# A change to a kernel

A Trainium2 kernel in raw Bass. Each change is traced through the code before it is run; then its result is given, and at the end why.

## The inputs

From the reference program:

~~~python
kernel_name = 'mk_conv_preact_d2_conv_nchw256_8bf67e'
~~~

The reference program's inputs, by name, type and shape:

~~~text
x: float32 [8, 256, 64, 64]
L0_conv_w_off: float32 [27, 256, 3, 3]
L0_conv_b_off: float32 [27]
L0_conv_w_conv: float32 [256, 2304]
L1_conv_g1: float32 [1, 256, 1, 1]
L1_conv_mem_kv: float32 [2, 4, 32, 4]
L1_conv_w_qkv: float32 [384, 256]
L1_conv_w_out: float32 [256, 128]
L1_conv_b_out: float32 [256]
L1_conv_g2: float32 [1, 256, 1, 1]
~~~

## The kernel

This version passes the check below. Parts that the changes do not touch are left out, as marked.

~~~python
from collections import namedtuple
from contextlib import ExitStack
import concourse.bass as bass
import numpy as np
from concourse import mybir
NI, C, H, W = 8, 256, 64, 64
HW = H * W
P = 128
NH = C // P
KK = 9
R = 3
QR, QC = 8, 16
# ... lines 13 to 19 left out
NB = H // PR
# ... lines 21 to 25 left out
TAPS = [(0, 1), (2, 3), (4, 5), (6, 7), (8,)]
NF = len(TAPS)
NJ = MB * NT
NS = 3
XR = H + R
PADR = H + 2
SX, SA = 16.0, 16.0
SW = 256.0
HEADS, DH = 4, 32
HID = HEADS * DH
MEM = 4
CH = 512
NC = HW // CH
RC = CH // W
UP = 256
NU = HW // UP
AHEAD = 4
# ... lines 43 to 49 stand in the diff
    t = {}
    t["ident16"] = np.eye(P, dtype=np.float16)
    t["ident32"] = np.eye(P, dtype=np.float32)
    t["ones32"] = np.ones((P, P), np.float32)
    per = C // 32
    t["group_mean"] = ((p[:, None] // per == p[None] // per) / per).astype(np.float32)
    t["head_mask"] = (p[:, None] // DH == p[None] // DH).astype(np.float32)
    sel = np.zeros((P, 2, P), np.float32)
    for j in range(4):
        for k in range(KK):
            for e in range(NE):
                sel[32 * j + k, 0, k * NE + e] = 1
                sel[32 * j + 2 * KK + k, 1, k * NE + e] = 1
            sel[32 * j + KK + k, 0, 64 + k] = 1
            sel[32 * j + k, 0, 96 + k] = 1
    t["spread"] = sel
    sy = np.zeros((P, KK, PR, P), np.float16)
# ... lines 67 to 93 left out
TABLES = ["ident16", "ident32", "ones32", "group_mean", "head_mask", "spread", "pick_y", "pick_x",
# ... lines 95 to 106 left out
def deform_attention(nc, ctx, ni, dram, out):
# ... lines 108 to 119 left out
    wt = sb("wt", [P, KK * NH, 2, C], f16)
    wofft = sb("wofft", [P, KK * NH, 2, 32], f16)
    wqkvt = sb("wqkvt", [P, NH, 3 * HID], f32)
    woutt = sb("woutt", [P, C], f32)
    ident16 = sb("ident16", [P, P], f16)
    ident32 = sb("ident32", [P, P], f32)
# ... lines 126 to 146 left out
    bout = sb("bout", [P, C], f32)
# ... lines 148 to 155 left out
    c1 = sb("c1", [P, 7, NB], f32)
    c2 = sb("c2", [P, 8, 16], f32)
    work = sb("work", [P, 29696], f32)
    def carve(at, n, dt):
        m = n if dt == f32 else n // 2
        v = work[:, at:at + m]
        return v if dt == f32 else v.bitcast(dt)
    xt = carve(0, 2 * NT * 512, f16).rearrange("p (u t c) -> p u t c", u=2, t=NT)
    A_AT = (3072, 9472)
    a_hl = [[carve(A_AT[n] + 1152 * s, KK * MP, f16).rearrange("p (k n) -> p k n", k=KK) for s in range(2)]
            for n in range(2)]
    off_hl = [carve(5376 + CH // 2 * n, CH, f16) for n in range(2)]
    offs = carve(17408, HW, f32)
    t_abs = carve(11776, 512, f32)
    a_full = carve(12288, 512, f32)
    NSB = NH * MB * KK * RP
    S = [[carve(12800 + 2304 * (2 * n + s), NSB, f16).rearrange("p (h u k n) -> p h u k n", h=NH, u=MB, k=KK)
          for s in range(2)] for n in range(2)]
    xs = [carve(22016 + NH * XW * n, NH * XW, f32).rearrange("p (h n) -> p h n", h=NH) for n in range(2)]
    xp = [carve(24576 + NH * XW * n, 2 * NH * XW, f16).rearrange("p (s h n) -> p s h n", s=2, h=NH) for n in range(2)]
    stage = [carve(27136 + 512 * n, 1024, f16) for n in range(2)]
    r_hat, r_sig, r_d = (carve(28160 + CH * n, CH, f32) for n in range(3))
    far_py, far_px, far_m, far_hx, far_t, far_a = (carve(9472 + GK * P * n, GK * P, f32) for n in range(6))
    far_hl = [carve(9472 + 6 * GK * P + GK * P // 2 * n, GK * P, f16) for n in range(2)]
    kv = carve(9472, NB * (2 * HID + 1), f32).rearrange("p (t e) -> p t e", e=2 * HID + 1)
    q_soft = carve(17696, HW, f32)
    an = [carve(at, 1024, f32).rearrange("p (h n) -> p h n", h=NH) for at in (21792, 22816)]
# ... lines 183 to 189 stand in the diff
    kred = carve(28576, 128, f32)
    kdiag = carve(28704, 128, f32)
    ctxn = carve(28832, 128, f32)
    ctxt = carve(28960, 128, f32)
    m2 = carve(29088, 256, f32)
    ekm = carve(29344, 8, f32)
    ekmt = carve(29352, 128, f32)
    wc_raw = x[:, :, :].rearrange("p h n -> p (h n)")[:, 0:NH * KK * C].rearrange("p (h n) -> p h n", h=NH)
    wc_hl = [carve(9472 + 2304 * n, 4608, f16).rearrange("p (h n) -> p h n", h=NH) for n in range(2)]
    wo_raw = x[:, :, :].rearrange("p h n -> p (h n)")[:, 4608:4608 + KK * C]
    wo_hl = [carve(14080 + 1152 * n, KK * C, f16) for n in range(2)]
    wq_raw = work[:, 0:3 * C].rearrange("p (a c) -> p a c", a=3)
    wu_raw = work[:, 1024:1024 + NH * HID].rearrange("p (a c) -> p a c", a=NH)
    bank = [ctx.enter_context(nc.psum_tensor(f"bank{n}", [P, 512], f32)) for n in range(8)]
    xtd = nc.dram_tensor("xt_scratch", (ni * XR + R, W, 2 * C), f16, kind="Internal").ap()
    S_ = {}
    def s(name):
        if name not in S_:
            S_[name] = sem(name)
        return S_[name]
# ... lines 210 to 216 stand in the diff
    BANK_F0, BANK_F1 = 6, 7
    BANK_U, BANK_T = (5, 6), 7
    BANK_FAR = (0, 1, 6)
    NWT = KK * NH * 4 // 8
    N_CONST = 22
    NWO = 5
    def stand(eng):
        eng.sem_inc(s(f"stood_{eng.engine.name}"), 1)
    def some_far(eng):
        eng.wait_ge(s("far_flag_ready"), 1)
        stand(eng)
        return eng.value_load(far_flag[0:1, 0:1], min_val=0, max_val=1) > 0
    def chunk_steps(plan, g):
        return [(c, g - plan.at - plan.space * c) for c in range(NC) if 0 <= g - plan.at - plan.space * c <= LAST_STEP]
    def front_end(plan):
        return plan.at + plan.space * (NC - 1) + LAST_STEP
    def statistics_at(plan, g):
# ... lines 234 to 240 left out
    def _(sp):
        for name, tile in (("ident16", ident16), ("ident32", ident32), ("ones32", ones32),
# ... lines 243 to 245 left out
            full = tile[tuple(slice(None) for _ in tile.shape)]
# ... lines 247 to 258 left out
        sp.dma_start(bout[:, :], dram["L1_conv_b_out"].rearrange("(o n) -> o n", o=1).to_broadcast([P, C])
# ... lines 260 to 264 left out
        for n in range(ni + 1):
            sp.dma_start(xtd[XR * n:XR * n + R, :, :].rearrange("r (a w) c -> (r a) (w c)", a=32),
                         vhat[0:R * 32, 0:2 * W * C // 32]).then_inc(s("zero_rows"), 16)
# ... lines 268 to 307 left out
        def front_alone(n, image):
            for g in range(front_end(ALONE) + 1):
                front(n, image, g, ALONE)
            scratch_written(n)
            stand(sp)
        sp.wait_ge(s("prepared"), 1)
        sp.wait_ge(s("zero_rows"), 16 * (ni + 1))
        front_alone(0, 0)
        for u in range(2):
            source_tiles(0, 0, u)
        for c in range(NC):
            load(0, c)
        def output(i, image, c):
            sp.wait_ge(s("y_ready"), i * NU + (c + 1) * (CH // UP) + OPEN)
            if i is not image:
                stand(sp)
            sp.dma_start(out[image].rearrange("h p n -> p h n")[:, :, c * CH:(c + 1) * CH],
                         x[:, :, c * CH:(c + 1) * CH]).then_inc(s(f"y_out{c}"), 16)
        def macros(i):
            last = i == ni - 1
            for g in range(NM * NJ + 1):
# ... lines 329 to 335 stand in the diff
                            load(i, c)
                for u, n in ((1, m), (0, m + 1)):
                    if j == NT * (1 - u) and 1 <= n <= (NM - 1 if last else NM):
                        sp.wait_ge(s("sampled"), (i * NM + n) * NJ + (u + 1) * NT)
                        if n == NM:
                            scratch_written(i + 1)
                        source_tiles(i + n // NM, n % NM, u)
                if not last:
                    n = i + 1
                    front(n, n, g, INLINE)
        for i in range(ni):
            macros(i)
        for c in range(NC):
            output(ni - 1, ni - 1, c)
        with sp.If(some_far(sp)):
            with sp.Fori(0, ni) as k:
                i = sp.snap(k + ni, min_val=ni, max_val=2 * ni)
# ... lines 353 to 369 left out
    def _(pool):
# ... lines 371 to 373 left out
        for name in OPENED2:
# ... lines 375 to 402 left out
    def gn_sums(layer, d, n):
# ... lines 404 to 410 left out
        d.inc(nc.vector.tensor_tensor(g[:, 1, :], mv[layer][:, :, 0], mv[layer][:, :, 0], ALU.mult))
        d.wait()
        nc.vector.tensor_tensor(g[:, 1, :], g[:, 1, :], mv[layer][:, :, 1], ALU.add).then_inc(s(f"gn_sums{layer}"), 1)
    def gn_variance(layer, d, n, means):
# ... lines 415 to 418 left out
        d.inc(nc.vector.tensor_tensor(g[:, 4, :], g[:, 2, :], g[:, 2, :], ALU.mult))
# ... lines 420 to 423 left out
    def gn_scale(layer, d, n):
# ... lines 425 to 428 left out
        d.inc(nc.vector.tensor_tensor(g[:, 7, :], g[:, 6, :], g[:, 6, :], ALU.mult))
        d.wait()
        d.inc(nc.vector.tensor_tensor(g[:, 7, :], g[:, 7, :], g[:, 4, :], ALU.mult))
        d.wait()
        d.inc(nc.vector.tensor_scalar(g[:, 7, :], g[:, 7, :], -0.5, 1.5, ALU.mult, ALU.add))
        d.wait()
        sc = SX if layer == 0 else 1.0
        d.inc(nc.vector.scalar_tensor_tensor(g[:, 9, :], g[:, 6, :], sc, g[:, 7, :], ALU.mult, ALU.mult))
        d.wait()
        d.inc(nc.vector.scalar_tensor_tensor(g[:, 10, :], g[:, 2, :], -1.0, g[:, 9, :], ALU.mult, ALU.mult))
# ... lines 439 to 441 left out
    def _(dve):
        d = Count(dve, s("dve_prep"))
        def scale_of(n, rows, raw, back):
# ... lines 445 to 452 left out
            d.inc(nc.vector.tensor_scalar(wall[:, n, 3:4], wall[:, n, 1:2], back, None, ALU.mult))
            d.wait()
            d.inc(nc.vector.tensor_scalar(wall[:, n, 2:3], wall[:, n, 2:3], SW, None, ALU.mult))
            d.wait()
        dve.wait_ge(s("wc_in"), 16)
        scale_of(0, slice(0, P), wc_raw, 1.0 / (SW * SX * SA))
        d.inc(nc.vector.tensor_scalar(wc_raw, wc_raw, wall[:, 0, 2:3], None, ALU.mult))
# ... lines 460 to 464 left out
        scale_of(1, slice(0, P), wo_raw, 1.0 / (SW * SX))
# ... lines 466 to 468 left out
        d.inc(nc.vector.tensor_scalar(wo_raw, wo_raw, wall[:, 1, 2:3], None, ALU.mult))
# ... lines 470 to 483 left out
        for a in range(3):
            for h in range(NH):
                n = a * NH + h
                dve.wait_ge(s("wa_ready"), n + 1)
                nc.vector.tensor_scalar(wqkvt[:, h, a * P:(a + 1) * P], bank[2 + n % 2][:, 0:P], g1[:, h:h + 1],
                                        float(C) ** 0.5, ALU.mult, ALU.mult).then_inc(s("wa_copied"), 1)
# ... lines 490 to 501 left out
        d.inc(nc.vector.tensor_scalar(bias_r[:, 1:2], bias_r[:, 1:2], 0.5, None, ALU.mult))
        d.inc(nc.vector.tensor_scalar(boff_half[:, :], boff_all[:, :], 0.5, None, ALU.mult))
# ... lines 504 to 508 left out
        ocn = Count(dve, s("dve_oc"))
# ... lines 510 to 514 left out
        def inside(c):
            return slice(W if c == 0 else 0, XW - W if c == NC - 1 else XW)
        def normalize(n, c):
            dve.wait_ge(s(f"xs_in{c % 2}"), (n * NC + (NC + c) // 2 + 1) * 16)
            for h in range(NH):
                v = xs[c % 2][:, h, inside(c)]
                nc.vector.tensor_scalar(v, v, gst[0][:, 9, h:h + 1], gst[0][:, 10, h:h + 1], ALU.mult,
                                        ALU.add).then_inc(s("xn_ready"), 1)
        def low_part(n, c, h):
            dve.wait_ge(s("xn_hi"), (n * NC + c) * NH + h + 1)
            hi, lo = (xp[c % 2][:, part, h, inside(c)] for part in range(2))
            if h == 0 and c in (0, NC - 1):
                edge = slice(0, W) if c == 0 else slice(XW - W, XW)
# ... lines 528 to 534 left out
        def offset_step(n, c, k):
            cols = slice(c * CH, (c + 1) * CH)
            if k == 10:
# ... lines 538 to 542 left out
                nc.vector.tensor_scalar(r_d[64:105, :], r_d[64:105, :], -8.0, SX, ALU.max, ALU.mult).then_inc(s("r_read"), 1)
# ... lines 544 to 550 left out
            if k == 12:
# ... lines 552 to 556 left out
                rd.inc(nc.vector.scalar_tensor_tensor(r_hat[0:63, :], r_sig[0:63, :], 1.0, r_hat[0:63, :], ALU.add,
                                                      ALU.mult))
# ... lines 559 to 567 left out
        def front(n, g, plan):
# ... lines 569 to 578 left out
            for c, k in chunk_steps(plan, g):
# ... lines 580 to 585 left out
                if k == 8 and isinstance(n, int):
                    dve.wait_ge(s("off_copied"), n * NC + c + 1)
                    nc.vector.scalar_tensor_tensor(off_hl[1], bank[BANK_F1][:, :], wall[:, 1, 3:4], off_hl[0], ALU.mult,
# ... lines 589 to 597 left out
        def coefficients(q, f):
            n = MP * len(TAPS[f])
            dve.wait_ge(s("a_lo"), q + OPEN)
            dve.wait_ge(s("hx_read"), q + 1 + 2)
            dve.wait_ge(s("hy_ready"), q + 1)
            nc.vector.scalar_tensor_tensor(a_full[:, 0:n], t_abs[:, 0:n], 1.0, bank[BANK_HY][:, 0:n],
                                           ALU.subtract, ALU.mult).then_inc(s("a_full"), 1)
        def coefficients_low(q, par, f):
# ... lines 606 to 608 left out
            nc.vector.scalar_tensor_tensor(lo, a_full[:, 0:n], 0.0, hi, ALU.max, ALU.subtract).then_inc(s("a_lo"), 1)
        def front_alone(n):
            for g in range(front_end(ALONE) + 1):
                front(n, g, ALONE)
# ... lines 613 to 620 left out
        def add_conv(i, m):
            dve.wait_ge(s("conv_done"), i * NM + m + 1 + 2)
            for h in range(NH):
                v = x[:, h, ds(m * MP, MP)]
                ins = nc.vector.scalar_tensor_tensor(v, bank[BANK_O][:, h * MP:(h + 1) * MP], wall[:, 0, 3:4], v,
                                                     ALU.mult, ALU.add)
            ins.then_inc(s("x1_ready"), 1)
            dve.wait_ge(s("x1_ready"), i * NM + m + 1 + OPEN)
            for h in range(NH):
                ins = nc.vector.bn_stats(st[1][:, h, ds(m, 1), :], x[:, h, ds(m * MP, MP)])
            ins.then_inc(s("st1_ready"), 1)
        O_STEPS = 2
        def output_step(i, n):
            if n < NU:
                at = i * NU + n
                cs = slice(2 * (n % 8), 2 * (n % 8) + 2)
                ocn.at(at * O_STEPS)
                dve.wait_ge(s("o_sqrt"), at + 1 + 2)
                ocn.inc(nc.vector.tensor_scalar(c1[:, 4, cs], c1[:, 3, cs], 1e-12 / float(C) ** 0.5, None, ALU.max))
# ... lines 640 to 653 stand in the diff
                    ins = nc.vector.scalar_tensor_tensor(v, bank[BANK_T][:, h * UP:(h + 1) * UP], g2[:, h:h + 1], v,
                                                         ALU.mult, ALU.add)
                ins.then_inc(s("y_ready"), 1)
        def macros(i):
            last = i == ni - 1
            if i > 0:
                for n in range(AHEAD):
                    output_step(i - 1, n)
            for g in range(NM * NJ):
                m, j = divmod(g, NJ)
                f, par = j // 2, m % 2
                if f < NF and (m + 1 < NM or not last):
                    if j % 2 == 0:
                        coefficients(group_of(i, m + 1) + f, f)
# ... lines 668 to 674 stand in the diff
                if i == ni - 2 and g == front_end(INLINE) + 1:
                    farthest()
                if i == ni - 2 and g == front_end(INLINE) + 4:
                    flag()
                if m >= 1 and j == NJ - 1:
                    if m % 2 == 1:
                        dve.wait_ge(s(f"x_in{m // 2}"), (i + 1) * 16)
                    add_conv(i, m - 1)
            add_conv(i, NM - 1)
        def far_image(i, far):
            def far_group(m, n, o):
                g = o // MB
                dve.wait_ge(s("far_spread"), n + 1)
                for k in range(GK):
                    cols = slice(k * P, (k + 1) * P)
                    for b, dst, ch in ((0, far_py, g * GK + k), (1, far_px, KK + g * GK + k)):
                        ins = nc.vector.scalar_tensor_tensor(dst[:, cols], bank[BANK_FAR[b]][:, cols], boff_all[:, ch:ch + 1],
# ... lines 692 to 694 left out
                nc.vector.scalar_tensor_tensor(far_hx, far_m, 1.0, far_hx, ALU.add, ALU.mult).then_inc(s("far_hx_ready"), 1)
                dve.wait_ge(s("far_hx_ready"), n + 1)
                stand(dve)
                with dve.Fori(0, NB) as q:
# ... lines 699 to 701 left out
                    nc.vector.tensor_tensor(far_a, far_t, far_hx, ALU.mult).then_inc(s("far_a"), 1)
# ... lines 703 to 724 left out
        def layer1(i):
# ... lines 726 to 731 left out
            def normalized(n):
                if n >= 2:
                    dve.wait_ge(s("qkv_tile"), i * NB + 4 * (n - 1))
                for h in range(NH):
                    ins = nc.vector.tensor_scalar(an[n % 2][:, h, :], x[:, h, n * CH:(n + 1) * CH], gst[1][:, 9, h:h + 1],
                                                  gst[1][:, 10, h:h + 1], ALU.mult, ALU.add)
                ins.then_inc(s("an_ready"), 1)
            def summed(n):
                u = n % 2
                dve.wait_ge(s(f"sq_ready{u}"), i * (NC // 2) + n // 2 + 1 + OPEN)
                nc.vector.tensor_tensor(sq[u][:, 0, :], sq[u][:, 0, :], sq[u][:, 1, :], ALU.add).then_inc(s("sq_added"), 1)
            OD_STEPS = 1 + NC + 2
            def inverse_norm(n):
                cs = slice(4 * n, 4 * n + 4)
                od.at(i * OD_STEPS + 1 + n)
                dve.wait_ge(s("norm_sqrt"), i * NC + n + 1)
                od.inc(nc.vector.tensor_scalar(c1[:, 1, cs], c1[:, 0, cs], 1e-12, None, ALU.max))
                od.wait()
                nc.vector.reciprocal(c1[:, 2, cs], c1[:, 1, cs]).then_inc(s("rnorm"), 1)
# ... lines 751 to 780 left out
            def softened(n):
# ... lines 782 to 791 left out
                nc.vector.tensor_tensor(query(n), query(n), wide(rs), ALU.mult).then_inc(s("q_ready"), 1)
# ... lines 793 to 803 left out
            kd.inc(nc.vector.tensor_scalar(c2[:, 6, 3:4], c2[:, 6, 2:3], -1.0, None, ALU.mult))
            kd.wait()
            nc.vector.tensor_scalar(kdiag, ident32[:, :], c2[:, 6, 2:3], None, ALU.mult).then_inc(s("kdiag_ready"), 1)
# ... lines 807 to 820 left out
            dve.wait_ge(s("ctx_ready"), i + 1)
            od.at(i * OD_STEPS + 1 + NC)
            od.inc(nc.vector.reciprocal(c2[:, 6, 4:5], bank[7][:, HID:HID + 1]))
            od.wait()
            od.inc(nc.vector.tensor_scalar(ctxn, bank[7][:, 0:HID], c2[:, 6, 4:5], float(DH) ** -0.5, ALU.mult, ALU.mult))
            od.wait()
            nc.vector.tensor_tensor(ctxn, ctxn, head_mask[:, :], ALU.mult).then_inc(s("ctxn_ready"), 1)
            dve.wait_ge(s("ctx_t"), i + 1)
            nc.vector.tensor_copy(ctxt, bank[6][:, 0:P]).then_inc(s("ctxt_ready"), 1)
            dve.wait_ge(s("m2_psum"), i + 1)
            nc.vector.scalar_tensor_tensor(m2, bout[:, :], 1.0 / HEADS, bank[6][:, 0:C], ALU.mult,
                                           ALU.add).then_inc(s("m2_ready"), 1)
        dve.wait_ge(s("zero_rows"), 16 * (ni + 1))
        front_alone(0)
        for f in range(NF):
            coefficients(f, f)
            coefficients_low(f, 0, f)
# ... lines 838 to 844 stand in the diff
                i = dve.snap(k + ni, min_val=ni, max_val=2 * ni)
# ... lines 846 to 852 stand in the diff
        act.wait_ge(s("prepared"), 1)
        act.wait_ge(s("const_in"), 16 * N_CONST)
        ra = Count(act, s("act_r"))
        def high_part(n, c):
            act.wait_ge(s("off_ready"), n * NC + c - 2 + 1 + 2)
            v = slice(W if c == 0 else 0, XW - W if c == NC - 1 else XW)
            for h in range(NH):
                act.wait_ge(s("xn_ready"), (n * NC + c) * NH + h + 1)
                nc.scalar.activation(xp[c % 2][:, 0, h, v], xs[c % 2][:, h, v], ACT.Copy).then_inc(s("xn_hi"), 1)
        def front(n, g, plan):
            if g == plan.at - 3:
                act.wait_ge(s("gn_var0"), n + 1)
                nc.scalar.activation(gst[0][:, 5, :], gst[0][:, 4, :], ACT.Sqrt).then_inc(s("gn_sqrt0"), 1)
            for c, k in chunk_steps(plan, g):
                at = n * NC + c
                if k == 1:
                    high_part(n, c)
                if k == 5:
                    act.wait_ge(s("xt_ready0"), at + 1)
                    act.wait_ge(s("xt_out0"), at * 16 + OPEN)
                    nc.scalar.activation(stage[0], bank[BANK_F0][:, :].bitcast(f16), ACT.Copy).then_inc(s("xt_copied0"), 1)
                if k == 7:
                    act.wait_ge(s("off_ready"), at + 1 + 2)
                    nc.scalar.activation(off_hl[0] if isinstance(n, int) else offs[:, c * CH:(c + 1) * CH],
                                         bank[BANK_F1][:, :], ACT.Copy, scale=wall[:, 1, 3:4]).then_inc(s("off_copied"), 1)
                if k == 10:
# ... lines 879 to 881 left out
                    ra.inc(nc.scalar.activation(r_sig[0:63, :], bank[BANK_F1][0:63, :], ACT.Tanh, bias=bias_r[0:63, 1:2],
                                                scale=0.5))
                    ra.inc(nc.scalar.activation(r_hat[0:63, :], bank[BANK_F0][0:63, :], ACT.Abs, bias=bias_r[0:63, 0:1]))
                if k == 11:
                    ra.at(at * 2 + 2)
                    ra.wait()
                    nc.scalar.activation(r_hat[0:63, :], r_hat[0:63, :], ACT.Relu, bias=SA / 2,
                                         scale=-SA / 2).then_inc(s("r_act"), 1)
        def distance(q, f):
            n = MP * len(TAPS[f])
            act.wait_ge(s("hx_ready"), q + 1)
            act.wait_ge(s("a_full"), q - 1 + 1 + 2)
            nc.scalar.activation(t_abs[:, 0:n], bank[BANK_HX][:, 0:n], ACT.Abs, bias=small[:, 0:1],
                                 scale=1.0 / SX).then_inc(s("hx_read"), 1)
        def coefficients_high(q, par, f):
            act.wait_ge(s("a_full"), q + 1 + 2)
            hi = a_hl[par][0][:, TAPS[f][0]:TAPS[f][-1] + 1, :].rearrange("p k n -> p (k n)")
            nc.scalar.activation(hi, a_full[:, 0:MP * len(TAPS[f])], ACT.Relu).then_inc(s("a_hi"), 1)
        def front_alone(n):
            for g in range(front_end(ALONE) + 1):
                front(n, g, ALONE)
        def sampled_high(tau, par, j):
            u, t = j // NT, j % NT
            a, e = COLS[t]
            act.wait_ge(s("sampled"), tau + 1 + NJ)
            src = bank[BANK_S[j % NS]][:, 0:NH * KK * PR * (e - a)].rearrange("p (h k n) -> p h k n", h=NH, n=e - a)
# ... lines 908 to 926 stand in the diff
                for n in range(AHEAD):
                    output_unit(i - 1, n)
            for g in range(NM * NJ):
                m, j = divmod(g, NJ)
                f, par = j // 2, m % 2
                if j == 0:
                    act.wait_ge(s("conv_done"), i * NM + m - 1 + 2)
                if f < NF and (m + 1 < NM or not last):
                    if j % 2 == 0:
                        distance(group_of(i, m + 1) + f, f)
# ... lines 937 to 943 stand in the diff
        def far_image(i, far):
            def far_group(m, n, o):
                g = o // MB
                act.wait_ge(s("far_spread"), n + 1)
                for k in range(GK):
                    cols = slice(k * P, (k + 1) * P)
                    ch = 2 * KK + g * GK + k
                    nc.scalar.activation(far_m[:, cols], bank[BANK_FAR[2]][:, cols], ACT.Tanh, bias=boff_half[:, ch:ch + 1], scale=0.5)
                act.wait_ge(s("far_coords"), n + 1)
                nc.scalar.activation(far_px, far_px, ACT.Abs).then_inc(s("far_px_abs"), 1)
                act.wait_ge(s("far_px_abs"), n + 1)
                nc.scalar.activation(far_hx, far_px, ACT.Relu, bias=SA / 2, scale=-SA / 2).then_inc(s("far_hat"), 1)
                with act.Fori(0, NB) as q:
                    t = n * NB + q
                    act.wait_ge(s("far_a"), t + OPEN)
                    nc.scalar.activation(far_t, far_py, ACT.Abs, bias=far_rows[:, ds(MB * m + o % MB + NB - 1 - q, 1)]
                                         ).then_inc(s("far_py_abs"), 1)
                    act.wait_ge(s("far_py_abs"), t + 1)
                    nc.scalar.activation(far_t, far_t, ACT.Relu, bias=1.0, scale=-1.0).then_inc(s("far_hy"), 1)
            def far_high(n, o):
                u, g = o % MB, o // MB
                act.wait_ge(s("far_sampled"), n + 1)
                for h in range(NH):
                    src = bank[BANK_S[h]][:, 0:GK * P].rearrange("p (k n) -> p k n", k=GK)
                    ins = nc.scalar.activation(S[0][0][:, h, u, g * GK:(g + 1) * GK, :], src, ACT.Copy)
                ins.then_inc(s("far_s_hi"), 1)
            def far_macro(m):
                for o in range(NO):
                    far_group(m, (far * NM + m) * NO + o, o)
                    if o == 0:
                        act.wait_ge(s("conv_done"), i * NM + m + 2)
# ... lines 975 to 977 left out
        def layer1(i):
# ... lines 979 to 981 left out
            nc.scalar.activation(gst[1][:, 5, :], gst[1][:, 4, :], ACT.Sqrt).then_inc(s("gn_sqrt1"), 1)
            act.wait_ge(s("dve_gn1"), (i + 1) * GN_STEPS)
            def squares(n):
                u = n % 2
                act.wait_ge(s(f"sq_used{u}"), i * (NC // 2) + n // 2 + OPEN)
                for h in range(NH):
                    ins = nc.scalar.activation(sq[u][:, h, :], x[:, h, n * CH:(n + 1) * CH], ACT.Square,
                                               bias=gst[1][:, 10, h:h + 1], scale=gst[1][:, 9, h:h + 1])
                ins.then_inc(s(f"sq_ready{u}"), 1)
            def root(n):
                act.wait_ge(s(f"sq_used{n % 2}"), i * (NC // 2) + n // 2 + 1 + OPEN)
                nc.scalar.activation(c1[:, 0, 4 * n:4 * n + 4], bank[6 + n % 2][:, 0:4], ACT.Sqrt).then_inc(s("norm_sqrt"), 1)
# ... lines 994 to 996 left out
            for n in range(NC):
# ... lines 998 to 1000 left out
                for t in range(4):
                    ti = 4 * n + t
                    act.wait_ge(s("qkv_tile"), i * NB + ti + 1)
                    nc.scalar.activation(q_soft[:, ti * HID:(ti + 1) * HID], bank[t][:, 0:HID], ACT.Copy,
                                         scale=c1[:, 2, ti:ti + 1])
                    nc.scalar.activation(kv[:, ti, 0:2 * HID], bank[t][:, HID:3 * HID], ACT.Copy,
                                         scale=c1[:, 2, ti:ti + 1]).then_inc(s("tile_copied"), 1)
# ... lines 1008 to 1014 left out
                q_exponential(n)
            act.wait_ge(s("kdiag_ready"), i + 1)
            nc.scalar.activation(ekm[:, 0:MEM], memk[:, :], ACT.Exp, bias=c2[:, 6, 3:4]).then_inc(s("ekm_ready"), 1)
            for n in range(NC):
                u = n % 2
                act.wait_ge(s("k_shifted"), i * NC + n + 1)
                act.wait_ge(s(f"ctx_done{u}"), i * (NC // 2) + n // 2 + OPEN)
                nc.scalar.activation(ek[u], ekx[u], ACT.Exp).then_inc(s(f"ek_ready{u}"), 1)
                if n + 3 < NC:
                    q_exponential(n + 3)
                act.wait_ge(s("q_t"), i * NC + n + 1)
                nc.scalar.activation(q_soft[:, n * CH:(n + 1) * CH], bank[4 + n % 2][:, :],
                                     ACT.Copy).then_inc(s("q_t_copied"), 1)
        front_alone(0)
        for f in range(NF):
            distance(f, f)
            coefficients_high(f, 0, f)
# ... lines 1032 to 1038 stand in the diff
                i = act.snap(k + ni, min_val=ni, max_val=2 * ni)
# ... lines 1040 to 1046 stand in the diff
        mm = nc.tensor.matmul
        pe.wait_ge(s("const_in"), 16 * N_CONST)
        pe.wait_ge(s("wc_split"), 1)
        for e in range(NWT):
            if e >= 2:
                pe.wait_ge(s("wt_copied"), e - 1)
            b = bank[e % 2][:, :].bitcast(f16)
            for n in range(8):
                k, half, part, oh = (2 * e + n // 4) // NH, (2 * e + n // 4) % NH, n // 2 % 2, n % 2
                c0 = k * C + half * P
                ins = nc.tensor.transpose(b[:, n * P:(n + 1) * P], wc_hl[part][:, oh, c0:c0 + P], ident16[:, :])
            ins.then_inc(s("wt_ready"), 1)
        pe.wait_ge(s("wo_split"), 1)
        for e in range(NWO):
            pe.wait_ge(s("wt_copied"), NWT + e - 1)
            b = bank[(NWT + e) % 2][:, :].bitcast(f16)
            for n in range(min(8, 2 * KK * NH - 8 * e)):
                kh, part = (8 * e + n) // 2, n % 2
                tap, half = kh // NH, kh % NH
                c0 = tap * C + half * P
# ... lines 1067 to 1069 left out
        for n in range(9):
# ... lines 1071 to 1078 left out
            nc.tensor.transpose(bank[2 + n % 2][0:src.shape[1], 0:P], src, ident32[:, :]).then_inc(s("wa_ready"), 1)
        pe.wait_ge(s("wa_copied"), 8)
        mm(bank[3][:, 0:1], spread[0:27, 0, :], boff[:, :], start=True, stop=True)
        mm(bank[3][:, 1:2], spread[0:27, 1, :], boff[:, :], start=True, stop=True).then_inc(s("bias_rows"), 1)
# ... lines 1083 to 1096 left out
        def offsets(n, c, r0, r1):
            for r in range(r0, r1):
                for a, b in PASSES:
                    for j in range(4):
                        e = 4 * r + j
                        if e < KK * NH:
# ... lines 1103 to 1107 left out
                            ins = mm(dst[:, :, a0:a1], wofft[:, e, a, :], src[:, :, a0 + dx:a1 + dx],
                                     start=e < 4 and (a, b) == (0, 0), stop=e + 4 >= KK * NH and (a, b) == PASSES[-1],
                                     skip_group_check=True)
            if r1 == -(-KK * NH // 4):
                ins.then_inc(s("off_ready"), 1)
        def spread_out(n, c):
# ... lines 1114 to 1117 left out
            for e, b in enumerate((BANK_F0, BANK_F1)):
                if isinstance(n, int):
                    for part in range(2):
                        ins = mm(bank[b][:, :], spread16[:, e, :], off_hl[part], start=part == 0, stop=part == 1)
                else:
                    ins = mm(bank[b][:, :], spread[:, e, :], offs[:, c * CH:(c + 1) * CH], start=True, stop=True)
            ins.then_inc(s("r_ready"), 1)
        def front(n, g, plan):
            if g == plan.at - 5:
                pe.wait_ge(s("gn_sums0"), n + 1)
                mm(bank[BANK_F1][:, 0:4], group_mean[:, :], gst[0][:, 0:2, :].rearrange("p a h -> p (a h)"), start=True,
# ... lines 1129 to 1139 left out
        def coefficients(q, m, f):
            pe.wait_ge(s("hx_read"), q + 2)
            for e, k in enumerate(TAPS[f]):
                ins = mm(bank[BANK_HX][:, e * MP:(e + 1) * MP], pick_x[:, k, :], dxw[:, m * MP:(m + 1) * MP],
                         start=True, stop=True)
            ins.then_inc(s("hx_ready"), 1)
            pe.wait_ge(s("a_full"), q + 2)
            for e, k in enumerate(TAPS[f]):
                dst = bank[BANK_HY][:, e * MP:(e + 1) * MP].rearrange("p (u y x) -> p u y x", u=MB, y=PR)
                src = vhat[:, m * MP:(m + 1) * MP].rearrange("p (u y x) -> p u y x", u=MB, y=PR)
                for y in range(PR):
                    ins = mm(dst[:, :, y, :], pick_y[:, k, y, :], src[:, :, y, :], start=True, stop=True,
                             skip_group_check=True)
            ins.then_inc(s("hy_ready"), 1)
        def front_alone(n):
            for g in range(front_end(ALONE) + 1):
                front(n, g, ALONE)
        CONV = [(oh, k, half, a, b) for oh in range(NH) for k in range(KK) for half in range(NH) for a, b in PASSES]
        def conv(par, c0, c1):
            for c in range(c0, c1):
                oh, k, half, a, b = CONV[c]
                ins = mm(bank[BANK_O][:, oh * MP:(oh + 1) * MP].rearrange("p (u n) -> p u n", u=MB),
                         wt[:, k * NH + half, a, oh * P:(oh + 1) * P], S[par][b][:, half, :, k, :], start=c == 0,
                         stop=c % (len(CONV) // NH) == len(CONV) // NH - 1, skip_group_check=True)
            if c1 == len(CONV):
                ins.then_inc(s("conv_done"), 1)
        def output_step(i, n):
# ... lines 1167 to 1186 stand in the diff
            def sample(tau, m, j):
                u, t = j // NT, j % NT
                a0, a1 = COLS[t]
                n = KK * PR * (a1 - a0)
                if j == 0:
                    pe.wait_ge(s("a_lo"), group_of(i, m) + NF + OPEN)
                if t == 0:
                    pe.wait_ge(s(f"xt_in{u}"), (tiles_of(i, m) + 1) * (16 * NT))
                pe.wait_ge(s("s_lo"), tau + 1 - NS + NS)
                for h in range(NH):
                    dst = bank[BANK_S[j % NS]][:, h * n:(h + 1) * n].rearrange("p (k y x) -> p k y x", k=KK, y=PR)
                    for a, b in PASSES:
                        src = a_hl[m % 2][b][:, :, u * RP:(u + 1) * RP].rearrange("p k (y x) -> p k y x", y=PR)[:, :, :, a0:a1]
                        ins = mm(dst, xt[:, u, t, a * C + h * P:a * C + (h + 1) * P], src,
                                 start=h == 0 and (a, b) == (0, 0), stop=(a, b) == PASSES[-1], skip_group_check=True)
                ins.then_inc(s("sampled"), 1)
            def macro(m):
                cut = [0, 0] + [10 * n for n in range(1, 10)] + [99, 108]
                for j in range(NJ):
                    f, g = j // 2, m * NJ + j
                    if j % 2 == 0 and f < NF and (m + 1 < NM or not last):
                        if m + 1 == NM and j == 0:
# ... lines 1209 to 1219 stand in the diff
                        conv((m - 1) % 2, cut[j], cut[j + 1])
                    if not last:
                        if g == 2 * NJ:
                            pe.wait_ge(s("y_ready"), i * NU + OPEN)
                        front(i + 1, g, INLINE)
            if i > 0:
                for n in range(AHEAD):
                    output_step(i - 1, n)
            for m in range(NM):
                macro(m)
            pe.wait_ge(s("s_lo"), (i + 1) * (NM * NJ) + NS)
            pe.wait_ge(s("x1_ready"), i * NM + NM - 1 + OPEN)
            conv((NM - 1) % 2, 0, len(CONV))
        def far_image(i, far):
            def far_group(m, n, o):
                u, g = o % MB, o // MB
                for k in range(GK):
                    for b in range(3):
                        ch = b * KK + g * GK + k
                        ins = mm(bank[BANK_FAR[b]][:, k * P:(k + 1) * P], of_channel[:, ch:ch + 1].to_broadcast([P, P]),
# ... lines 1240 to 1244 left out
                for h in range(NH):
                    mm(dst[h], zero16[:, :], some, start=True, stop=False, skip_group_check=True)
                with pe.Fori(0, NB) as q:
# ... lines 1248 to 1250 left out
                    for h in range(NH):
                        for a, b in PASSES:
                            ins = mm(dst[h], xt[:, 0, 0, a * C + h * P:a * C + (h + 1) * P], far_hl[b], start=False,
                                     stop=False, skip_group_check=True)
                    ins.then_inc(s("far_used"), 1)
                for h in range(NH):
                    ins = mm(dst[h], zero16[:, :], some, start=False, stop=True, skip_group_check=True)
# ... lines 1258 to 1269 left out
        def layer1(i):
            pe.wait_ge(s("gn_sums1"), i + 1)
            mm(bank[0][:, 0:4], group_mean[:, :], gst[1][:, 0:2, :].rearrange("p a h -> p (a h)"), start=True,
               stop=True).then_inc(s("gn_means1"), 1)
            def sums(n):
# ... lines 1275 to 1277 left out
                for t in range(4):
                    ins = mm(bank[6 + n % 2][:, t:t + 1], sq[n % 2][:, 0, t * P:(t + 1) * P], ones32[:, 0:1], start=True,
# ... lines 1280 to 1282 left out
            for n in range(NC):
                pe.wait_ge(s("an_ready"), i * NC + n + 1)
                for t in range(4):
                    if n >= 1:
                        pe.wait_ge(s("tile_copied"), i * NB + 4 * (n - 1) + t + 1)
                    for h in range(NH):
                        ins = mm(bank[t][:, 0:3 * HID], an[n % 2][:, h, t * P:(t + 1) * P], wqkvt[:, h, :],
# ... lines 1290 to 1293 left out
            def q_transposes(n):
# ... lines 1295 to 1297 left out
                for t in range(4):
                    ins = nc.tensor.transpose(bank[4 + n % 2][:, t * P:(t + 1) * P],
                                              q_soft[:, n * CH + t * P:n * CH + (t + 1) * P], ident32[:, :])
                ins.then_inc(s("q_t"), 1)
            def context(n):
                u = n % 2
                pe.wait_ge(s(f"ek_ready{u}"), i * (NC // 2) + n // 2 + 1 + OPEN)
                for t in range(4):
                    ins = mm(bank[7][:, 0:HID + 1], ek[u][:, t * P:(t + 1) * P], kv[:, 4 * n + t, HID:2 * HID + 1],
# ... lines 1307 to 1309 left out
            nc.tensor.transpose(bank[6][:, 0:P], kred, ident32[:, :]).then_inc(s("kred_t"), 1)
            q_transposes(0)
            pe.wait_ge(s("kdiag_ready"), i + 1)
            mm(bank[6][:, 0:P], ones32[:, :], kdiag, start=True, stop=True).then_inc(s("kmb_ready"), 1)
            pe.wait_ge(s("ekm_ready"), i + 1)
            pe.wait_ge(s("kmb_copied"), i + 1)
            nc.tensor.transpose(bank[6][0:MEM, 0:P], ekm[:, 0:MEM], ident32[:, :]).then_inc(s("ekm_t"), 1)
# ... lines 1317 to 1319 left out
                context(n)
                if n + 2 < NC:
                    q_transposes(n + 2)
            pe.wait_ge(s("ekmt_ready"), i + 1)
            mm(bank[7][:, 0:HID + 1], ekmt[0:MEM, :], memv[:, :], start=False, stop=True,
               skip_group_check=True).then_inc(s("ctx_ready"), 1)
            pe.wait_ge(s("ctxn_ready"), i + 1)
            nc.tensor.transpose(bank[6][:, 0:P], ctxn, ident32[:, :]).then_inc(s("ctx_t"), 1)
            pe.wait_ge(s("ctxt_ready"), i + 1)
            mm(bank[6][:, 0:C], ctxt, woutt[:, :], start=True, stop=True).then_inc(s("m2_psum"), 1)
            pe.wait_ge(s("m2_ready"), i + 1)
            pe.wait_ge(s("q_t_copied"), (i + 1) * NC)
            pe.wait_ge(s("tile_copied"), (i + 1) * NB)
        front_alone(0)
        pe.wait_ge(s("r_done"), 1 + OPEN)
        for f in range(NF):
            coefficients(f, 0, f)
# ... lines 1337 to 1343 stand in the diff
                i = pe.snap(k + ni, min_val=ni, max_val=2 * ni)
# ... lines 1345 to 1351 stand in the diff
def build_program(nc, shapes, ni):
    dram = {}
    for name, (shape, dt) in shapes.items():
        dram[name] = nc.dram_tensor(f"in_{name}_dram", shape, dt, kind="ExternalInput").ap()
    dram["x_v"] = dram["x"].rearrange("n (h p) r w -> n h p (r w)", p=P)
    y = nc.dram_tensor("out_0_dram", (ni, C, H, W), mybir.dt.float32, kind="ExternalOutput").ap()
    with ExitStack() as ctx:
        deform_attention(nc, ctx, ni, dram, y.rearrange("n (h p) r w -> n h p (r w)", p=P))
def kernel(**inputs):
    import concourse.bacc as _bacc
    from concourse import mybir as _mybir
    from concourse.bass_utils import run_bass_kernel_spmd as _run
    nc = _bacc.Bacc("TRN2", target_bir_lowering=False, num_devices=1)
    arrays, shapes = {}, {}
    for name, a in [(n, inputs[n]) for n in _INS] + list(tables().items()):
        a = np.ascontiguousarray(a)
        arrays[f"in_{name}_dram"] = a
# ... lines 1369 to 1373 left out
~~~

## The check

Each version is built for the chip and then run in the instruction-level simulator with its race detector on. The run must end, and the outputs must be finite and agree with the reference within bounds. A version can fail by a data race, a semaphore race, a deadlock, NaN or inf, wrong values, a read of memory that it has not written, or a refusal by the build. The simulator fills memory that was never written with NaN and refuses most reads of bytes that still belong to an earlier tile. The race detector takes semaphore waits and drains, with what follows from them, as order. Queue order serves between TensorE's matmuls and transposes, except in the row-tile case below; on another engine it does not order a compute instruction's write after an earlier compute instruction's read, whatever the distance. It also counts as data races, when nothing orders them, two engines on one PSUM bank and 32-partition quadrant, reads included; two matmuls from different row tiles of one tiling mode into one bank and quadrant; and two Pool instructions in which different Q7 cores both read or both write the same 16 partitions, the cores being counted from each operand's start partition. A wait on an engine's compute instruction covers its earlier compute instructions. Most reads of SBUF or PSUM bytes last written under another tensor's name are refused, padding included.

## Change 1, to the kernel above

~~~diff
--- before.py
+++ after.py
@@ -43,7 +43,7 @@
 EPS = 1e-5
 XW = (RC + 2) * W
 Plan = namedtuple("Plan", "stats gap at space")
-INLINE, ALONE = Plan(17, 5, 60, 16), Plan(0, 1, 14, 7)
+INLINE, ALONE = Plan(18, 5, 60, 16), Plan(0, 1, 14, 7)
 LAST_STEP = 14
 def tables():
     p = np.arange(P)
@@ -183,7 +183,6 @@
     sq = [carve(23840 + 1024 * n, 1024, f32).rearrange("p (h n) -> p h n", h=NH) for n in range(2)]
     ek = [carve(25888 + 512 * n, 512, f32) for n in range(2)]
     ekx = [carve(26912 + 512 * n, 512, f32) for n in range(2)]
-    odiag = [carve(26912 + UP * n, UP, f32) for n in range(2)]
     ow = [carve(21792 + 512 * n, 512, f32) for n in range(3)]
     kmx = carve(27936, 512, f32)
     kmb = carve(28448, 128, f32)
@@ -210,7 +209,7 @@
     OPEN = 1
     OPENED = ["xt_out0", "xt_out1", "far_used", "y_ready", "r_done", "r_act", "r_read", "sq_ready0", "sq_ready1",
               "ek_ready0", "ek_ready1", "x1_ready", "far_a", "a_lo", "sq_used0", "sq_used1", "ctx_done0", "ctx_done1", "far_s_lo"]
-    OPENED2 = ["hx_read", "a_full", "conv_done", "off_ready", "o_sqrt", "o_copied"]
+    OPENED2 = ["hx_read", "a_full", "o_scaled", "conv_done", "off_ready", "o_sqrt", "o_copied"]
     OPENED_NS = ["s_lo"]
     block = ctx.enter_context(nc.Block())
     BANK_HX, BANK_HY, BANK_S, BANK_O = 0, 1, (2, 3, 4), 5
@@ -329,7 +328,7 @@
                 m, j = divmod(g, NJ)
                 if i > 0:
                     for c in range(NC):
-                        if g == max(0, 2 * c + 3 - AHEAD):
+                        if g == max(0, 2 * c + 4 - AHEAD):
                             output(i - 1, i - 1, c)
                         if g == max(5, 2 * NJ * c - 8):
                             sp.wait_ge(s(f"y_out{c}"), i * 16)
@@ -640,14 +639,12 @@
                 ocn.wait()
                 ocn.inc(nc.vector.reciprocal(c1[:, 5, cs], c1[:, 4, cs]))
                 ocn.wait()
-                if n >= 2:
-                    dve.wait_ge(s("o_turned"), at - 1)
-                for t in range(2):
-                    ins = nc.vector.tensor_scalar(odiag[n % 2][:, t * P:(t + 1) * P], ident32[:, :],
-                                                  c1[:, 5, cs.start + t:cs.start + t + 1], None, ALU.mult)
-                ins.then_inc(s("odiag_ready"), 1)
-            if n >= 1:
-                m, at = n - 1, i * NU + n - 1
+                if n >= 3:
+                    dve.wait_ge(s("o_turned"), at - 2)
+                nc.vector.tensor_scalar(ow[n % 3][:, C:2 * C], bank[BANK_U[n % 2]][:, C:2 * C], c1[:, 5, cs.start + 1:cs.start + 2],
+                                        None, ALU.mult).then_inc(s("o_scaled"), 1)
+            if n >= 2:
+                m, at = n - 2, i * NU + n - 2
                 dve.wait_ge(s("o_turned"), at + 1)
                 for h in range(NH):
                     v = x[:, h, m * UP:(m + 1) * UP]
@@ -668,7 +665,7 @@
                     else:
                         coefficients_low(group_of(i, m + 1) + f, 1 - par, f)
                 sampled_low(i * (NM * NJ) + g, par, j)
-                if i > 0 and AHEAD + g <= NU:
+                if i > 0 and AHEAD + g <= NU + 1:
                     output_step(i - 1, AHEAD + g)
                 if not last:
                     front(i + 1, g, INLINE)
@@ -838,7 +835,7 @@
         for i in range(ni):
             macros(i)
             layer1(i)
-        for n in range(NU + 1):
+        for n in range(NU + 2):
             output_step(ni - 1, n)
         with dve.If(some_far(dve)):
             with dve.Fori(0, ni) as k:
@@ -846,7 +843,7 @@
                 front_alone(i)
                 far_image(i, k)
                 layer1(i)
-                for n in range(NU + 1):
+                for n in range(NU + 2):
                     output_step(i, n)
     @block.scalar
     def _(act):
@@ -908,19 +905,25 @@
             hi = S[par][0][:, :, u, :, :].rearrange("p h k (y x) -> p h (k y) x", y=PR)[:, :, :, a:e]
             nc.scalar.activation(hi, src, ACT.Copy).then_inc(s("s_hi"), 1)
         def output_unit(i, n):
-            at = i * NU + n
-            cs = slice(2 * (n % 8), 2 * (n % 8) + 2)
-            act.wait_ge(s("o_psum"), at + 1)
-            act.wait_ge(s("o_sqrt"), at - 2 + 1 + 2)
-            for t in range(2):
-                ins = nc.scalar.activation(sq[n % 2][:, t, 0:C], bank[BANK_U[n % 2]][:, t * C:(t + 1) * C], ACT.Square,
-                                           accum_out=c1[:, 6, cs.start + t:cs.start + t + 1])
-            ins.then_inc(s("o_squared"), 1)
-            act.wait_ge(s("o_squared"), at + 1)
-            nc.scalar.activation(c1[:, 3, cs], c1[:, 6, cs], ACT.Sqrt, scale=1.0 / C).then_inc(s("o_sqrt"), 1)
-            if n >= 3:
-                act.wait_ge(s("o_turned"), at - 2)
-            nc.scalar.activation(ow[n % 3], bank[BANK_U[n % 2]][:, :], ACT.Copy).then_inc(s("o_copied"), 1)
+            if n >= 1:
+                m, at = n - 1, i * NU + n - 1
+                at5 = 2 * (m % 8)
+                act.wait_ge(s("o_scaled"), at + 1 + 2)
+                if m >= 3:
+                    act.wait_ge(s("o_turned"), at - 2)
+                nc.scalar.activation(ow[m % 3][:, 0:C], bank[BANK_U[m % 2]][:, 0:C], ACT.Copy,
+                                     scale=c1[:, 5, at5:at5 + 1]).then_inc(s("o_copied"), 1)
+            if n < NU:
+                at = i * NU + n
+                cs = slice(2 * (n % 8), 2 * (n % 8) + 2)
+                act.wait_ge(s("o_psum"), at + 1)
+                act.wait_ge(s("o_sqrt"), at - 2 + 1 + 2)
+                for t in range(2):
+                    ins = nc.scalar.activation(sq[n % 2][:, t, 0:C], bank[BANK_U[n % 2]][:, t * C:(t + 1) * C], ACT.Square,
+                                               accum_out=c1[:, 6, cs.start + t:cs.start + t + 1])
+                ins.then_inc(s("o_squared"), 1)
+                act.wait_ge(s("o_squared"), at + 1)
+                nc.scalar.activation(c1[:, 3, cs], c1[:, 6, cs], ACT.Sqrt, scale=1.0 / C).then_inc(s("o_sqrt"), 1)
         def macros(i):
             last = i == ni - 1
             if i > 0:
@@ -937,7 +940,7 @@
                     else:
                         coefficients_high(group_of(i, m + 1) + f, 1 - par, f)
                 sampled_high(i * (NM * NJ) + g, par, j)
-                if i > 0 and AHEAD + g < NU:
+                if i > 0 and AHEAD + g <= NU:
                     output_unit(i - 1, AHEAD + g)
                 if not last:
                     front(i + 1, g, INLINE)
@@ -1032,7 +1035,7 @@
         for i in range(ni):
             macros(i)
             layer1(i)
-        for n in range(NU):
+        for n in range(NU + 1):
             output_unit(ni - 1, n)
         with act.If(some_far(act)):
             with act.Fori(0, ni) as k:
@@ -1040,7 +1043,7 @@
                 front_alone(i)
                 far_image(i, k)
                 layer1(i)
-                for n in range(NU):
+                for n in range(NU + 1):
                     output_unit(i, n)
     @block.tensor
     def _(pe):
@@ -1167,20 +1170,20 @@
             if n < NU:
                 at = i * NU + n
                 pe.wait_ge(s("o_copied"), at - 2 + 1 + 2)
+                pe.wait_ge(s("o_scaled"), at - 2 + 1 + 2)
                 for t in range(2):
                     ins = mm(bank[BANK_U[n % 2]][:, t * C:(t + 1) * C], q_soft[:, n * UP + t * P:n * UP + (t + 1) * P], m2,
                              start=True, stop=True)
                 ins.then_inc(s("o_psum"), 1)
-            if n >= 1:
-                m, at = n - 1, i * NU + n - 1
+            if n >= 2:
+                m, at = n - 2, i * NU + n - 2
                 pe.wait_ge(s("o_copied"), at + 1 + 2)
-                pe.wait_ge(s("odiag_ready"), at + 1)
+                pe.wait_ge(s("o_scaled"), at + 1 + 2)
                 pe.wait_ge(s("y_ready"), at + OPEN)
                 for h in range(NH):
                     for t in range(2):
-                        ins = mm(bank[BANK_T][:, h * UP + t * P:h * UP + (t + 1) * P],
-                                 ow[m % 3][:, t * C + h * P:t * C + (h + 1) * P], odiag[m % 2][:, t * P:(t + 1) * P],
-                                 start=True, stop=True)
+                        ins = nc.tensor.transpose(bank[BANK_T][:, h * UP + t * P:h * UP + (t + 1) * P],
+                                                  ow[m % 3][:, t * C + h * P:t * C + (h + 1) * P], ident32[:, :])
                 ins.then_inc(s("o_turned"), 1)
         def macros(i):
             last = i == ni - 1
@@ -1209,11 +1212,12 @@
                             pe.wait_ge(s("r_done"), (i + 1) * NC + 1 + OPEN)
                         coefficients(group_of(i, m + 1) + f, (m + 1) % NM, f)
                     sample(i * (NM * NJ) + g, m, j)
-                    if i > 0 and AHEAD + g <= NU:
+                    if i > 0 and AHEAD + g <= NU + 1:
                         output_step(i - 1, AHEAD + g)
                     if m >= 1:
                         if g == NJ + 1 and i > 0:
                             pe.wait_ge(s("o_copied"), i * NU + 2)
+                            pe.wait_ge(s("o_scaled"), i * NU + 2)
                         if j == 1:
                             pe.wait_ge(s("s_lo"), i * (NM * NJ) + (m * NJ + NS))
                             pe.wait_ge(s("x1_ready"), i * NM + m - 1 + OPEN)
@@ -1337,7 +1341,7 @@
         for i in range(ni):
             macros(i)
             layer1(i)
-        for n in range(NU + 1):
+        for n in range(NU + 2):
             output_step(ni - 1, n)
         with pe.If(some_far(pe)):
             with pe.Fori(0, ni) as k:
@@ -1345,7 +1349,7 @@
                 front_alone(i)
                 far_image(i, k)
                 layer1(i)
-                for n in range(NU + 1):
+                for n in range(NU + 2):
                     output_step(i, n)
 _INS = ["x", "L0_conv_w_off", "L0_conv_b_off", "L0_conv_w_conv", "L1_conv_g1", "L1_conv_mem_kv", "L1_conv_w_qkv",
         "L1_conv_w_out", "L1_conv_b_out", "L1_conv_g2"]
~~~

### Trace

1. The hunks in order.
 - `INLINE` stats goes from 17 to 18.
 - `odiag` (work 26912..) is removed.
 - `o_scaled` joins `OPENED2`.
 - SP's `output` moves from 2c+3-AHEAD to 2c+4-AHEAD.
 - DVE `output_step` writes `ow[n%3][:, C:2C]` from bank `BANK_U[n%2]` and lags the y update to n-2; ranges grow to NU+2.
 - ACT `output_unit` copies and scales half 0 of unit n-1 before the squares of unit n; ranges grow to NU+1.
 - PE waits on `o_scaled`, lags by 2, and transposes with `ident32` into bank 7 in place of the diagonal matmul.
 - At g == NJ+1, PE gains an `o_scaled` wait.

2. Sizes. NU = 4096/256 = 16. `cut` has 13 entries, so NJ = 12. `kv` runs over NB tiles of `HID` tokens, so NB = 32 and PR = 2. C = 256, so `ow[n]` is 512 words at 21792, 22304 and 22816, and one BANK_U bank holds two 256-column halves.

3. Are the values the same? Formerly the turn was `ow` against diag(c1[:,5]), per token half t. Now half 1 is multiplied by `c1[:, 5, cs.start + 1]` on DVE and half 0 by `c1[:, 5, at5:at5 + 1]` on ACT, with at5 = 2*(m%8) equal to cs.start of unit m. The transpose of `ow[:, t*C+h*P ...]` lands at `h*UP + t*P`, the same place as before. All operands are fp32, the identity is the fp32 `ident32`, and the output is an fp32 PSUM bank. Nothing accumulates in bank 7, so the cleared bits of PSUM do no harm. The numbers agree.

4. Operand legality. DVE reads one PSUM tensor plus a [P,1] SBUF scalar and writes SBUF. ACT Copy with an AP scale is already used with `scale=c1[:, 2, ti:ti + 1]`. Both are legal.

5. Do DVE and ACT meet on one BANK_U bank? The Trainium skill's PSUM page counts ACT and DVE reads together as a collision. For unit n, ACT squares the bank, waits `o_squared`, and raises `o_sqrt`. DVE waits `o_sqrt >= at+1+2` before its read. ACT's copy of unit n comes in `output_unit(n+1)` after `o_scaled >= at+1+2`. So the three reads are in a chain. PE rewrites the bank for n+2 only after `o_copied` and `o_scaled` at `at-2+1+2`, which for n+2 is unit n counted past two openers. Every pair is ordered.

6. Reuse of `ow`. At n = 3, DVE writes slot 0 after `o_turned >= at-2`, i.e. unit 0 turned; at n = 15, unit 12 turned. ACT for m has the same formula. For n = 0..2 there is no such wait: the bytes were `an`, `xs` or `S[1][1]`. DVE has passed `o_sqrt(n)`, which follows `o_psum(n)`, which follows PE's qkv reads of `an` on the PE queue; the earlier users lie before layer1. ACT passes `o_scaled`, which follows that again. PE reads `ow` only after both `o_copied` and `o_scaled` of unit m, so both halves are written.

7. Is `c1[:,5]` safe as ACT's scale? The reciprocal is followed by `ocn.wait()` and then the scaling instruction that raises `o_scaled`, so ACT's wait covers it. Slot reuse is eight units later: DVE's write for n+8 follows `o_sqrt(n+8)`, which ACT raises long after its copy of unit n, and a wait on an engine's compute instruction covers earlier compute instructions of that engine. `ocn` still has two steps per unit, matching `O_STEPS = 2`.

8. Can the steps wait on each other for ever? Order for step n:
 - PE(n) needs copy(n-2), which is in ACT unit n-1, and scaled(n-2), in DVE step n-2; then y of unit n-3, in DVE step n-1.
 - ACT(n) needs scaled(n-1), in DVE step n-1, then `o_psum(n)`.
 - DVE(n) needs `o_sqrt(n)` from ACT(n), and `o_turned(n-2)` from PE(n).

 Each dependence goes to an earlier step or down PE, ACT, DVE within one step. In the prelude, n = 0..3 closes so on all three engines. In `macros`, step 4+g follows sample, `sampled_high` and `sampled_low` of g, which flow the same way. No cycle appears.

9. Ends of ranges. PE and DVE reach AHEAD+g = 17 at g = 13; DVE's step 17 handles unit 15. ACT's condition `AHEAD + g <= NU` reaches unit 16 at g = 12, copying unit 15. PE step 17 at g = 13 precedes the conv block in the same trip, so bank 5 is not reused early: `o_copied` and `o_scaled >= i*NU + 2` mean all i*NU units plus two openers. ACT at g = 12 waits for `conv_done` of i*NM+2, i.e. the previous image only. After the last image, 18, 17 and 18 steps give the same totals, and the far loop repeats them.

10. `S[1][1]` spans words 19712..22016 and so overlaps `ow[0]` in 21792..22016. Does the extra trip collide? Those words are the end of the h = 1, u = 1 block, written from j = 6, g = 18; unit 15 in slot 0 is turned by PE at g = 13, and DVE waits for `o_turned` in its step 17 at g = 13. For `q_soft`, the last matmul read is step 15 at g = 11, before PE's sample of g = 12 that gates the first `S[1]` write. Both hold.

11. SP. `output` for chunk c waits for units to 2c+1, i.e. DVE step 2c+3 at g = 2c-1, and SP now asks at 2c; c = 7 falls at g = 14. `load(i, 0)` at g = 5 comes after c = 0's output at 0, and `load(i, 1)` at g = 16 after g = 2. Source tiles issued at SP g = 12 wait on y of unit 13, DVE g = 11, which needs no tile from them. The statistics begin at 18, after SP passed every `y_ready`, and so after every `ow` and `sq` use.

12. Does stats = 18 overrun the mean? The body of `statistics_at` is left out. If there is one statistics trip per chunk, the last is 18+35 = 53 and at - 53 = 7; ALONE has 14 - 7 = 7, so the margin equals the one the other plan already has.

13. Openers. The Pool loop over `OPENED2` is left out in part. `o_scaled` stands before `o_copied` in that list, and PE waits on `o_copied` first. DVE's first increment follows `o_psum(0)`, itself after PE's opener waits. With the unseen body treating the names alike, no foreign increment meets a wait. `odiag_ready` has no remaining printed waiter.

14. Weighing. No fault was found. The riskiest new access is DVE's read of BANK_U beside ACT's reads; it is closed by `act.wait_ge(s("o_scaled"), at + 1 + 2)` together with DVE's `o_sqrt` wait. What remains open is in the omitted statistics and opener lines. The forecast is that the check passes.

Verdict before the run: it passes the check (chance of passing: 88 in 100).

### Result

The version passed the check. It also gave the right result on a Trainium2 chip.

## Why change 1 passed

A near version failed with a data race:

~~~text
PsumBankConflict: PSUM bank conflict (core 0): Activation READ(bank5) and the earlier DVE READ(bank5) both use PSUM bank 5, partitions 0-31, and nothing orders them: the earlier instruction is DVE instruction #891 and engine Activation is only synchronized with DVE instructions through #890.
[cut]
~~~

From that version to this one:

~~~diff
--- before.py
+++ after.py
@@ -44,5 +44,5 @@
 XW = (RC + 2) * W
 Plan = namedtuple("Plan", "stats gap at space")
-INLINE, ALONE = Plan(17, 5, 60, 16), Plan(0, 1, 14, 7)
+INLINE, ALONE = Plan(18, 5, 60, 16), Plan(0, 1, 14, 7)
 LAST_STEP = 14
 def tables():
@@ -909,5 +909,5 @@
                 m, at = n - 1, i * NU + n - 1
                 at5 = 2 * (m % 8)
-                act.wait_ge(s("dve_oc"), (at + 1) * 2)
+                act.wait_ge(s("o_scaled"), at + 1 + 2)
                 if m >= 3:
                     act.wait_ge(s("o_turned"), at - 2)
~~~

The tightest place is one PSUM bank read by two engines. DVE scales the upper half of `bank[BANK_U[n % 2]]` while ACT later copies the lower half of the same bank and partitions. The check counts reads by two engines on one bank and quadrant as a conflict, and the PSUM page of the Trainium skill reports errors for ScalarE and VectorE reads there, disjoint columns included.

`act.wait_ge(s("o_scaled"), at + 1 + 2)` keeps them apart, because the DVE read itself raises `o_scaled`. On the other side, DVE's `o_sqrt` wait places its read after ACT's squares, and PE rewrites the bank only after both `o_copied` and `o_scaled`.

The near version had `act.wait_ge(s("dve_oc"), (at + 1) * 2)`. With `O_STEPS = 2`, those two counts are the maximum and the reciprocal. That makes `c1[:, 5]` ready but does not cover the next instruction, the scaling read. The message agrees: Activation is synchronized with DVE through #890, and the unordered read is #891 on bank5, `BANK_U[0]`. The message names no lines; #890 is likely the reciprocal and #891 likely the scaling. The other line that differs, the statistics start of `INLINE`, does not touch this wait.

The trace in hindsight. The forecast was right, and step 5 decided it with the same wait that the near version lacked.

Step 3 is false in "Nothing accumulates in bank 7": `layer1` sums the context there, ending with `mm(bank[7][:, 0:HID + 1], ekmt[0:MEM, :], memv[:, :], start=False, stop=True`. DVE reads that sum before `m2_ready`, which PE awaits before any output step. `spread_out` accumulates in bank 7 (`BANK_F1`) too, with `start=part == 0`, but inline only from g = 60 on, after the last output step at g = 13. So the conclusion stands.

Steps 12 and 13 rested on left-out lines, the statistics body and the opening loop. The pass settles for this build that the later statistics start and the two openers of `o_scaled` work. Recounted, 18 + 35 = 53, and step 17 falls at g = 13.

To carry over. When a change splits the evacuation of one PSUM bank and quadrant between ScalarE and VectorE, check that the second reader is ordered after the first reader's own access, not only after the instruction that made its scalar operand ready.
